# Low-rank attention, id-sorted gated layer, and top-one routed feed-forward, with normalisation

A Trainium2 kernel in raw Bass, and a series of changes to it. Each change is traced through the code, then its result is given.

The kernel runs softmax attention over four sequences, normalises the rows and scatters them into `scr1`, from which they are reloaded as `T` = 11 tiles of 128 rows. Each tile passes through a gated layer: the tensor engine runs `tx`, `up`, `th` and `down`, the scalar engine copies and applies SiLU, and the vector engine multiplies in `hidden` and, except for the tiles in `ADDED_BY_PE`, sums in `residual`. For each group of tiles `choose` picks an expert per row, `rank` counts rows in the PSUM view `pR`, `place` turns the counts into slots, and the Pool engine scatters the rows into `scr2`. The rows come back as expert blocks and go through four quarters of a feed-forward layer, whose result is normalised and scattered to `out`. Each engine runs its own queue, and counting semaphores such as `y_done`, `y_read`, `mask_ready` and `r_done` order the queues.

## The inputs

The reference program's inputs, by name, type and shape:

~~~text
x: float32 [4, 256, 256]
itok_BxS_13_99985: int32 [4, 256]
ctx_2048: float32 [4, 256, 256]
L0_attn_Wq: float32 [64, 256]
L0_attn_Wk: float32 [64, 256]
L0_attn_Wv: float32 [256, 256]
L0_attn_Wo: float32 [256, 256]
L0_ffn_Wr: float32 [256, 4]
L0_ffn_br: float32 [4]
L0_ffn_Wg: float32 [4, 256, 1024]
L0_ffn_Wu: float32 [4, 256, 1024]
L0_ffn_Wd: float32 [4, 1024, 256]
~~~

## The kernel

This version passes the check below. Parts that the changes do not touch are left out, as marked.

~~~python
from contextlib import ExitStack
import numpy as np
import concourse.bass as bass
from concourse import mybir
ALU = mybir.AluOpType
ACT = mybir.ActivationFunctionType
AX = mybir.AxisListType
F32 = mybir.dt.float32
F32R = mybir.dt.float32r
BF16 = mybir.dt.bfloat16
I32 = mybir.dt.int32
P = 128
D = 256
DK = D // P
BATCH, SEQ = 4, 256
TOKENS = BATCH * SEQ
CHUNKS = TOKENS // P
RANK = 64
E = 4
VOCAB = 12500
PER_EXPERT = VOCAB // E
F = 1024
NQ = 4
FQ = F // NQ
T = (TOKENS + E * (P - 1)) // P
EPS = 1e-5
FAR = float(1 << 20)
LOG, TOK, ROW = D, D + E, 264
XL = D + E
QKW = DK * 2 * RANK
REGION = TOKENS
BLOCKS2 = E * (REGION // P) + 1
PIECE = 512
GU = DK * 2 * FQ
CHUNK = GU + (FQ // P) * D
SLOTS = 3
CW = E + D + E
EARLY = 3
LATE = T - EARLY
SORTED = BATCH - 1
ROUTED = 7
WHOLE1 = -(-(TOKENS - E * (P - 1)) // P)
BLOCKS = E * CHUNKS
GROUPS = [(0, 3), (3, 5), (5, 7), (7, 9), (9, 11)]
ADDED_BY_PE = (T - 2, T - 1)
GROUP_OF = {t: n for n, (a, b) in enumerate(GROUPS) for t in range(a, b)}
GROUP_ENDING = {b - 1: n for n, (a, b) in enumerate(GROUPS)}
def route_kernel(nc, aw, xT_in, x_in, ids_in, wr_in, br_in, ctx_in, ctxn_in, wffn_in, out):
    scr1 = nc.dram_tensor("x1_sorted", (T * P, ROW), F32).ap()
    scr2 = nc.dram_tensor("x2_sorted", (BLOCKS2 * P, ROW), F32).ap()
    with ExitStack() as ctx:
        def sb(name, shape, dt=F32):
            return ctx.enter_context(nc.sbuf_tensor(name, shape, dt))
        def sem(name):
            return ctx.enter_context(nc.semaphore(name))
# ... lines 56 to 64 left out
        hid = sb("hid", [P, 2, FQ])
        ones_f = sb("ones_f", [P, P])
        wrc = sb("wrc", [P, DK, E])
        br_all = sb("br_all", [P, E])
        logit = sb("logit", [P, T, E])
        nmr = sb("nmr", [P, 2])
        mv2 = sb("mv2", [P, T, 2])
        ve2 = sb("ve2", [P, T])
        nm2 = sb("nm2", [P, T])
        rstd2 = sb("rstd2", [P, T])
        nmr2 = sb("nmr2", [P, T])
        padrow = sb("padrow", [P, ROW])
        ident = sb("ident", [P, P])
        below = sb("below", [P, P], BF16)
        ones = sb("ones", [P, P], BF16)
# ... lines 80 to 136 left out
        def carve(n):
            cut[0] += n
            return arena[:, cut[0] - n:cut[0]]
# ... lines 140 to 143 left out
        woT = awt[:, 768:768 + DK * D].rearrange("p (k n) -> p k n", k=DK)
        wvo = carve(DK * D).rearrange("p (k n) -> p k n", k=DK)
        zt = carve(2 * 2 * D).rearrange("p (b c d) -> p b c d", b=2, c=2)
        at = carve(2 * 2 * SEQ).rearrange("p (b i j) -> p b i j", b=2, i=2)
        aT = carve(2 * 2 * SEQ).rearrange("p (b j i) -> p b j i", b=2, j=2)
        qk = carve(2 * 2 * SEQ).rearrange("p (b w i) -> p b w i", b=2, w=2)[0:RANK]
        acc = arena[:, 0:T * D].rearrange("p (t d) -> p t d", t=T)
        is_slot = arena[:, T * D:T * D + T * BLOCKS].rearrange("p (t j) -> p t j", t=T)
        HALF = E * CHUNK
        CTXN, CTX = E * DK * D, E * DK * CW
        phase2 = w_hi[:, HALF + CTXN:HALF + CTXN + CTX + 4 * D].bitcast(F32)
        ctx_f = phase2[:, 0:CTX]
        ctx4 = ctx_f.rearrange("p (e k n) -> p e k n", e=E, k=DK)
# ... lines 157 to 159 left out
        def x2s(t, part):
            o = t * 2 * D + part * D
            return xr[:, o:o + D]
        bank = [ctx.enter_context(nc.psum_tensor(f"bank{i}", [P, 512], F32)) for i in range(8)]
        pQK, pZ, pS, pT, pR1, pW = bank[0], bank[1], bank[2:4], bank[4], bank[6], bank[7]
        pO = [bank[5], bank[7]]
        pX, pG, pH, pY = [bank[0], bank[7]], [bank[1], bank[5]], bank[2], [bank[3], bank[4]]
        pR = bank[6][:, 0:(T + 2) * (E + 1)].rearrange("p (t e) -> p t e", e=E + 1)
        pWrSum, pBr, pM = bank[5][:, 0:E], bank[5][:, 8:8 + E], pR1[:, 160:160 + E * DK * E]
        fX = [bank[0], bank[7]]
        fA, fH, fY = [bank[1], bank[5]], [bank[2], bank[6]], [bank[3], bank[4]]
        d_aqk, d_avo, d_xT0, d_xT, d_x, d_ids, d_wr = (
            sem(n) for n in ("d_aqk", "d_avo", "d_xT0", "d_xT", "d_x", "d_ids", "d_wr"))
        d_init1, d_init2 = sem("d_init1"), sem("d_init2")
        d_chunk = [sem(f"d_chunk{i}") for i in range(SLOTS)]
        d_rows = [sem(f"d_rows{t}") for t in range(T)]
# ... lines 176 to 188 left out
        silu_done, h_done, ht_done, hhi_done, hlo_done = (
            sem(n) for n in ("silu_done", "h_done", "ht_done", "hhi_done", "hlo_done"))
        y_done, y_read = sem("y_done"), sem("y_read")
        d_ctxn = sem("d_ctxn")
        br_done, wrc_ready, m_done, router = (
            sem(n) for n in ("br_done", "wrc_ready", "m_done", "router"))
        aggr_ready, x1_copied, h1_copied = sem("aggr_ready"), sem("x1_copied"), sem("h1_copied")
        aggr2_ready, rstd2_ready, nmr2_ready, nm2_ready = (
            sem(n) for n in ("aggr2_ready", "rstd2_ready", "nmr2_ready", "nm2_ready"))
        pool_step, valid_step, valid_ready = sem("pool_step"), sem("valid_step"), sem("valid_ready")
        y_evicted = sem("y_evicted")
        nrs_ready, shift2_ready = sem("nrs_ready"), sem("shift2_ready")
        x2_ready, nmr_ready = sem("x2_ready"), sem("nmr_ready")
        mask_ready, r_done, slot_ready = (sem(n) for n in ("mask_ready", "r_done", "slot_ready"))
        tables, row_table = sem("tables"), sem("row_table")
        lexp_done, topw_ready = sem("lexp_done"), sem("topw_ready")
        out_ready = sem("out_ready")
        LN1, LN3 = 0, CHUNKS
        PIECES = CHUNK // PIECE
        def pieces_to(n):
            return n * PIECES
        def piece_list(n):
            got = []
# ... lines 212 to 215 left out
            return got
        all_pieces = [(n, i) + p for n in range(NQ * E) for i, p in enumerate(piece_list(n))]
        Q_PIECES = E * PIECES
        ACT_SPLITS = [2, 1, 3, 2, 2, 2]
        POOL_SPLITS = [4, 0, 0, 0, 8]
        assert sum(ACT_SPLITS) == sum(POOL_SPLITS) == Q_PIECES
        share = [0, 1, 1, 2, 1, 2, 1, 2, 1, 1, 0]
        assert sum(share) == Q_PIECES and len(share) == T
        def quarter_pieces(q, t):
            a = q * Q_PIECES + sum(share[:t])
            return range(a, a + share[t])
        CONSTS = 23
        items = [(q, t) for q in range(NQ) for t in range(T)]
        block = ctx.enter_context(nc.Block())
        @block.sync
        def _(sp):
            xT_rows = xT_in.rearrange("p (k n) -> p k n", k=DK)
            def load_chunk(n):
                if n >= SLOTS:
                    sp.wait_ge(split_lo, pieces_to(n - SLOTS + 1))
                sp.dma_start(stage[:, n % SLOTS, :], wffn_in[n]).then_inc(d_chunk[n % SLOTS], 16)
# ... lines 237 to 240 left out
            load_chunk(0)
            sp.dma_start(buf[:, 0:CHUNKS, 0:D], x_in.rearrange("p (c d) -> p c d", c=CHUNKS)).then_inc(d_x, 16)
            sp.wait_ge(pad_ready, 1)
            sp.dma_start(scr1[WHOLE1 * P:T * P, :].rearrange("(p r) c -> p r c", p=P),
                         padrow[:].unsqueeze(1).broadcast_to([P, T - WHOLE1, ROW])).then_inc(d_init1, 16)
            load_chunk(1)
            sp.dma_start(ctxn, ctxn_in.rearrange("p (e k f) -> p e k f", e=E, k=DK)).then_inc(d_ctxn, 16)
            load_chunk(2)
            sp.dma_start(ctx4[:, :, :, E:E + D], ctx_in.rearrange("p (e k d) -> p e k d", e=E, k=DK)).then_inc(d_ctx, 16)
# ... lines 250 to 253 left out
            def sorted_rows(t):
                sp.dma_start(rows[:, t, :], scr1[t * P:(t + 1) * P, :]).then_inc(d_rows[t], 16)
# ... lines 256 to 265 left out
            def first_row(t):
                return sp.value_load(row2[0:1, t:t + 1], min_val=0, max_val=(BLOCKS2 - 1) * P)
            def routed_row(t, r):
                sp.dma_start(rows[:, t, :], scr2[bass.ds(r, P), :]).then_inc(d_rows[t], 16)
# ... lines 270 to 285 left out
        def _(pool):
            def const(ins):
                ins.then_inc(consts, 1)
                const.n += 1
# ... lines 290 to 328 left out
            def split(k):
                _, _, src, hi, lo = all_pieces[k]
                pool.wait_ge(split_hi, k + 1)
                g.tensor_tensor(out=lo, in0=src, in1=hi.bitcast(F32), op=ALU.subtract).then_inc(split_lo, 1)
            def root(n, buf, i):
                pool.wait_ge(var_ready, n + 1)
                g.tensor_tensor(out=rstd[:, buf, i:i + 1], in0=mv[:, buf, i, 1:2], in1=mhalf[:, 0:1],
                                op=ALU.pow).then_inc(rstd_ready, 1)
            def scatter1(c):
                pool.wait_ge(row_ready, c + 1)
                g.indirect_dma_start(out=scr1, out_offset=bass.IndirectOffsetOnAxis(ap=slot1[:, c:c + 1], axis=0),
                                     in_=buf[:, c, :], in_offset=None, bounds_check=T * P - 1,
                                     oob_is_err=False).then_inc(d_scat1[c // (2 * SORTED)], 16)
            done = 0
            for _ in range(POOL_SPLITS[0]):
                split(done)
                done += 1
            pool.wait_ge(route1, 1)
            pool.wait_ge(d_init1, 16)
            for b in range(BATCH):
                for i in range(2):
# ... lines 350 to 356 left out
            def validity():
                for t in range(T):
                    pool.wait_ge(d_rows[t], 16)
                g.tensor_copy(buf[:, :, TOK], rows[:, :, TOK]).then_inc(valid_step, 1)
                g.tensor_scalar(out=valid[:], in0=rows[:, :, TOK], scalar1=float(TOKENS), scalar2=None,
                                op0=ALU.is_lt).then_inc(valid_step, 1)
                pool.wait_ge(valid_step, 2)
                g.tensor_tensor(out=prio2[:], in0=prio[:].unsqueeze(1).broadcast_to([P, T, E]),
                                in1=valid[:].unsqueeze(2).broadcast_to([P, T, E]), op=ALU.mult).then_inc(valid_ready, 1)
            def root2(n):
                a, b = GROUPS[n]
                pool.wait_ge(aggr2_ready, n + 1)
                g.tensor_scalar(out=ve2[:, a:b], in0=mv2[:, a:b, 1], scalar1=EPS, scalar2=None,
                                op0=ALU.add).then_inc(pool_step, 1)
                pool.wait_ge(pool_step, n + 1)
                g.tensor_tensor(out=rstd2[:, a:b], in0=ve2[:, a:b], in1=mhalf[:, a:b],
                                op=ALU.pow).then_inc(rstd2_ready, 1)
                if b > ROUTED:
                    return
                g.tensor_scalar(out=nm2[:, a:b], in0=mv2[:, a:b, 0], scalar1=-1.0, scalar2=None,
                                op0=ALU.mult).then_inc(nm2_ready, 1)
                pool.wait_ge(rstd2_ready, n + 1)
                pool.wait_ge(nm2_ready, n + 1)
                g.tensor_tensor(out=nmr2[:, a:b], in0=nm2[:, a:b], in1=rstd2[:, a:b],
                                op=ALU.mult).then_inc(nmr2_ready, 1)
            def scatter2(t):
                pool.wait_ge(slot_ready, GROUP_OF[t] + 1)
                pool.wait_ge(x2_ready, t + 1)
                g.indirect_dma_start(out=scr2, out_offset=bass.IndirectOffsetOnAxis(ap=slot2[:, t:t + 1], axis=0),
                                     in_=buf[:, t, :], in_offset=None, bounds_check=E * REGION - 1,
                                     oob_is_err=False).then_inc(d_scat2[t // ROUTED], 16)
            validity()
            root2(0)
            root2(1)
            pool.wait_ge(d_init2, 32)
            for t in range(0, 3):
                scatter2(t)
# ... lines 394 to 406 left out
            for t in range(T):
                if t + 1 < T:
                    root(LN3 + t + 1, (t + 1) % 2, 0)
                pool.wait_ge(out_ready, t + 1)
                g.indirect_dma_start(out=out, out_offset=bass.IndirectOffsetOnAxis(ap=outidx[:, t:t + 1], axis=0),
                                     in_=buf[:, t, 0:D], in_offset=None, bounds_check=TOKENS - 1,
                                     oob_is_err=False).then_inc(d_out, 16)
        @block.tensor
        def _(pe):
            mm, tr = nc.tensor.matmul, nc.tensor.transpose
            def split_mm(dst, xhi, xlo, whi, wlo, start, stop):
                mm(dst, xhi, whi, start=start, stop=False)
                mm(dst, xhi, wlo, start=False, stop=False)
                return mm(dst, xlo, whi, start=False, stop=stop)
            idle_rhs = ones[:].unsqueeze(1).broadcast_to([P, 4, P])
            def idle_products(n):
                for _ in range(n):
                    mm(bank[2][:, :].rearrange("p (a b) -> p a b", a=4), ones[:], idle_rhs, start=True, stop=True)
# ... lines 425 to 447 left out
            mm(pR1[:, 64:64 + E], ones[:], m1cum[:, CHUNKS, :], start=True, stop=True)
            mm(pR1[:, 72:72 + E], ones[:], m1cum[:, 2 * SORTED, :], start=True, stop=True).then_inc(r1_done, 1)
            pe.wait_ge(d_wr, 32)
            for k in range(DK):
                mm(pWrSum, ones_f[:], wr[:, k, :], start=k == 0, stop=k == DK - 1)
            mm(pBr, one_row[:], br[:], start=True, stop=True).then_inc(br_done, 1)
            def ctx_router():
                pe.wait_ge(d_ctxn, 16)
                pe.wait_ge(wrc_ready, 1)
                pe.wait_ge(route1, 1)
                for e in range(E):
                    for f in range(DK):
                        o = (e * DK + f) * E
                        for k in range(DK):
                            last = mm(pM[:, o:o + E], ctxn[:, e, k, f * P:(f + 1) * P], wrc[:, k, :],
                                      start=k == 0, stop=k == DK - 1)
                last.then_inc(m_done, 1)
            def z_of(b):
                pe.wait_ge(wvo_copied, 1)
                if b >= 1:
                    pe.wait_ge(z_copied, b)
                for i in range(2):
                    for k in range(DK):
                        o = b * SEQ + i * P
                        last = mm(pZ[:, i * D:(i + 1) * D], xT[:, k, o:o + P], wvo[:, k, :],
                                  start=k == 0, stop=k == DK - 1)
                last.then_inc(z_done, 1)
            def scores(b):
                pe.wait_ge(qk_copied, 2 * (b + 1))
                if b >= 2:
                    pe.wait_ge(exp_done, 2 * (b - 1))
                for i in range(2):
                    last = mm(pS[b % 2][:, i * SEQ:(i + 1) * SEQ], qk[:, b % 2, 0, i * P:(i + 1) * P],
                              qk[:, b % 2, 1, :], start=True, stop=True)
                last.then_inc(s_done, 1)
# ... lines 483 to 511 left out
                    qk_of(b + 2)
                mix(b)
                if b + 2 < BATCH:
                    z_of(b + 2)
                    scores(b + 2)
            ctx_router()
            offs = {}
            def ctx_off(t):
                offs[t] = pe.value_load(off1[0:1, t:t + 1], min_val=0, max_val=(E - 1) * DK * CW)
                return offs[t]
            def tx(t):
                pe.wait_ge(d_rows[t], 16)
                if t >= 2:
                    pe.wait_ge(x1_copied, t - 1)
                for k in range(DK):
                    last = tr(pX[t % 2][:, k * P:(k + 1) * P], rows[:, t, k * P:(k + 1) * P], ident[:])
                last.then_inc(x_done, 1)
            def up(t):
                off = ctx_off(t)
                pe.wait_ge(x1_copied, t + 1)
                if t >= 2:
                    pe.wait_ge(h_done, t - 1)
                for k in range(DK):
                    last = mm(pG[t % 2][:, 0:E + D], x1T[t % 2][:, k * P:(k + 1) * P], ctx_f[:, bass.ds(off + k * CW, E + D)],
                              start=k == 0, stop=k == DK - 1)
                last.then_inc(g_done, 1)
            def th(t):
                pe.wait_ge(h_done, t + 1)
                if t >= 1:
                    pe.wait_ge(h1_copied, t)
                for k in range(DK):
                    last = tr(pH[:, k * P:(k + 1) * P], hid[:, t % 2, k * P:(k + 1) * P], ident[:])
                last.then_inc(ht_done, 1)
            def down(t):
                if t >= 2:
                    pe.wait_ge(y_read, t - 1)
                if t in ADDED_BY_PE:
                    pe.wait_ge(silu_done, t + 1)
                    mm(pY[t % 2][:, 0:D + E], ident[:], rows[:, t, 0:XL], start=True, stop=False)
                pe.wait_ge(h1_copied, t + 1)
                off = offs.pop(t)
                for k in range(DK):
                    last = mm(pY[t % 2][:, 0:D + E], h1T[t % 2][:, k * P:(k + 1) * P],
                              ctx_f[:, bass.ds(off + (k * CW + E), D + E)],
                              start=k == 0 and t not in ADDED_BY_PE, stop=k == DK - 1)
                last.then_inc(y_done, 1)
            def rank(n):
                a, b = GROUPS[n]
                pe.wait_ge(mask_ready, n + 1)
                mm(pR[:, a:b, :], below[:], m2[:, a:b, :], start=False, stop=False, skip_group_check=True)
                for s in range(a, b):
                    end = T + 2 if s < ROUTED else T + 1
                    last = mm(pR[:, s + 1:end, :], ones[:], m2[:, s:s + 1, :].broadcast_to([P, end - s - 1, E + 1]),
                              start=False, stop=s == T - 1, skip_group_check=True)
                last.then_inc(r_done, 1)
            pe.wait_ge(d_ctx, 16)
            pe.wait_ge(router, 2)
            pe.wait_ge(tables, 1)
            pe.wait_ge(route1, 1)
            mm(pR[:, :, :], ones[:], base8[:], start=True, stop=False, skip_group_check=True)
            pe.wait_ge(o_read, CHUNKS)
            idle_products(4)
            tx(0)
            for i in range(T + 2):
                if i == EARLY:
                    th(i - 1)
                    down(i - 2)
                    tx(i)
                    tx(i + 1)
                    up(i)
                else:
                    if i + 1 < T and i + 1 != EARLY:
                        tx(i + 1)
                    if i < T:
                        up(i)
                    if 1 <= i <= T:
                        th(i - 1)
                    if i == 10:
                        rank(2)
                    if 2 <= i:
                        down(i - 2)
                    if i == 6:
                        rank(0)
                    if i == 8:
                        rank(1)
            idle_products(10)
            rank(3)
            idle_products(4)
            rank(4)
            def ftx(t):
                pe.wait_ge(d_rows[t], 32)
                if t >= 2:
                    pe.wait_ge(xlo_done, t - 1)
                for k in range(DK):
                    last = tr(fX[t % 2][:, k * P:(k + 1) * P], rows[:, t, k * P:(k + 1) * P], ident[:])
                last.then_inc(x_done, 1)
            def w_off(j):
                t = items[j][1]
                offs[j] = pe.value_load(off2[0:1, t:t + 1], min_val=0, max_val=(E - 1) * CHUNK)
                return offs[j]
            def fup(j):
                q, t = items[j]
                off = w_off(j)
                if t == 0:
                    pe.wait_ge(split_lo, (q + 1) * Q_PIECES)
                if q == 0:
                    pe.wait_ge(xlo_done, t + 1)
                if j >= 2:
                    pe.wait_ge(h_done, T + j - 1)
                for k in range(DK):
                    w = bass.ds(off + ((q % 2) * E * CHUNK + k * 2 * FQ), 2 * FQ)
                    last = split_mm(fA[j % 2][:, :], x2s(t, 0)[:, k * P:(k + 1) * P], x2s(t, 1)[:, k * P:(k + 1) * P],
                                    w_hi[:, w], w_lo[:, w], k == 0, k == DK - 1)
                last.then_inc(g_done, 1)
            def fth(j):
                pe.wait_ge(h_done, T + j + 1)
                if j >= 2:
                    pe.wait_ge(hlo_done, j - 1)
                for k in range(FQ // P):
                    last = tr(fH[j % 2][:, k * P:(k + 1) * P], hid[:, (T + j) % 2, k * P:(k + 1) * P], ident[:])
                last.then_inc(ht_done, 1)
            def fdown(j):
                q, t = items[j]
                pe.wait_ge(hlo_done, j + 1)
                if j >= 2:
                    pe.wait_ge(y_read, T + j - 1)
                b = j % 2
                off = offs.pop(j)
                for k in range(FQ // P):
                    w = bass.ds(off + ((q % 2) * E * CHUNK + GU + k * D), D)
                    last = split_mm(fY[j % 2][:, 0:D], hT[:, b, 0, k * P:(k + 1) * P], hT[:, b, 1, k * P:(k + 1) * P],
                                    w_hi[:, w], w_lo[:, w], k == 0, k == FQ // P - 1)
                last.then_inc(y_done, 1)
            pe.wait_ge(tables, 2)
            ftx(0)
            for i in range(len(items) + 2):
                if i == EARLY:
                    fth(i - 1)
                    fdown(i - 2)
                    pe.wait_ge(tables, 3)
                    ftx(i)
                    ftx(i + 1)
                    fup(i)
                else:
                    if i + 1 < T and i + 1 != EARLY:
                        ftx(i + 1)
                    if i < len(items):
                        fup(i)
                    if 1 <= i <= len(items):
                        fth(i - 1)
                    if i >= 2:
                        fdown(i - 2)
        @block.scalar
        def _(act):
# ... lines 666 to 669 left out
            def copy_qk(b):
                act.wait_ge(qk_done, b + 1)
                if b >= 2:
                    act.wait_ge(s_done, b - 1)
                for w in range(2):
                    a(qk[:, b % 2, w, :], pQK[w * RANK:(w + 1) * RANK, 0:SEQ], ACT.Copy).then_inc(qk_copied, 1)
            def copy_z(b):
                act.wait_ge(z_done, b + 1)
                if b >= 2:
                    act.wait_ge(o_done, 2 * (b - 1))
                a(zt[:, b % 2, :, :].rearrange("p c d -> p (c d)"), pZ[:, :], ACT.Copy).then_inc(z_copied, 1)
            def exps(b):
                act.wait_ge(negmax_ready, b + 1)
# ... lines 683 to 687 left out
            def split(k):
                n, _, src, hi, _ = all_pieces[k]
                act.wait_ge(d_chunk[n % SLOTS], 16 * (n // SLOTS + 1))
                if n >= E:
                    act.wait_ge(y_done, T + (n // E - 1) * T)
                a(hi, src, ACT.Copy).then_inc(split_hi, 1)
            act.wait_ge(consts, CONSTS)
            a(gate[:, 0, 0:1], ones_f[:, 0:1], ACT.Exp)
            done = [0]
            def splits(n):
                for _ in range(n):
                    split(done[0])
                    done[0] += 1
# ... lines 701 to 707 left out
            for b in range(BATCH):
                act.wait_ge(t_done, b + 1)
                if b >= 2:
                    act.wait_ge(o_done, 2 * (b - 1))
                a(aT[:, b % 2, :, :].rearrange("p j i -> p (j i)"), pT[:, :], ACT.Copy).then_inc(aT_copied, 1)
                if b + 1 < BATCH:
                    exps(b + 1)
# ... lines 715 to 717 left out
                if b + 2 < BATCH:
                    copy_z(b + 2)
            assert done[0] == Q_PIECES
            a(gate[:, 0, 0:1], ones_f[:, 0:1], ACT.Silu)
            act.wait_ge(wrc_ready, 1)
            a(ctx4[:, :, :, 0:E], wrc[:].unsqueeze(1).broadcast_to([P, E, DK, E]), ACT.Copy).then_inc(router, 1)
            act.wait_ge(m_done, 1)
            a(ctx4[:, :, :, E + D:CW], pM.rearrange("p (e k n) -> p e k n", e=E, k=DK), ACT.Copy).then_inc(router, 1)
            def x1copy(t):
                act.wait_ge(x_done, t + 1)
                if t >= 2:
                    act.wait_ge(g_done, t - 1)
                a(x1T[t % 2], pX[t % 2][:, 0:D], ACT.Copy).then_inc(x1_copied, 1)
            def silu(t):
                act.wait_ge(g_done, t + 1)
                if t >= 2:
                    act.wait_ge(h_done, t - 1)
                a(rows[:, t, LOG:LOG + E], pG[t % 2][:, 0:E], ACT.Copy)
                a(gate[:, t % 2, :], pG[t % 2][:, E:E + D], ACT.Silu).then_inc(silu_done, 1)
            def h1copy(t):
                act.wait_ge(ht_done, t + 1)
                if t >= 2:
                    act.wait_ge(y_done, t - 1)
                a(h1T[t % 2], pH[:, 0:D], ACT.Copy).then_inc(h1_copied, 1)
            def norm2(t):
                if t < ROUTED:
                    act.wait_ge(nmr2_ready, GROUP_OF[t] + 1)
                else:
                    act.wait_ge(shift2_ready, t - ROUTED + 1)
                a(buf[:, t, 0:D], buf[:, t, 0:D], ACT.Identity, bias=nmr2[:, t:t + 1],
                  scale=rstd2[:, t:t + 1]).then_inc(x2_ready, 1)
            def shift2(n):
                s, e = GROUPS[n]
                act.wait_ge(rstd2_ready, n + 1)
                a(nrs2[:, s:e], rstd2[:, s:e], ACT.Copy, scale=-1.0).then_inc(nrs_ready, 1)
                act.wait_ge(nrs_ready, n - GROUP_OF[ROUTED] + 1)
                for t in range(s, e):
                    a(nmr2[:, t:t + 1], mv2[:, t, 0:1], ACT.Identity, scale=nrs2[:, t:t + 1]).then_inc(shift2_ready, 1)
            def evict(t):
                act.wait_ge(y_done, t + 1)
                a(buf[:, t, 0:XL], pY[t % 2][:, 0:XL], ACT.Copy).then_inc(y_evicted, 1)
            NORMS_AT = {6: (0, 1), 7: (2,), 8: (3, 4), 10: (5, 6)}
            x1copy(0)
            for i in range(T + 1):
                if i == EARLY:
                    h1copy(i - 1)
                    x1copy(i)
                    x1copy(i + 1)
                    silu(i)
                else:
                    if i + 1 < T and i + 1 != EARLY:
                        x1copy(i + 1)
                    if i < T:
                        silu(i)
                    if 1 <= i:
                        h1copy(i - 1)
                for t in NORMS_AT.get(i, ()):
                    norm2(t)
            for t in ADDED_BY_PE:
                evict(t)
            for n in range(GROUP_OF[ROUTED], len(GROUPS)):
                shift2(n)
                for t in range(*GROUPS[n]):
                    norm2(t)
            def fxhi(t):
                act.wait_ge(x_done, T + t + 1)
                a(x2s(t, 0), fX[t % 2][:, 0:D], ACT.Copy).then_inc(xhi_done, 1)
            def fsilu(j):
                act.wait_ge(g_done, T + j + 1)
                act.wait_ge(h_done, T + j - 1)
                a(gate[:, (T + j) % 2, :], fA[j % 2][:, 0:FQ], ACT.Silu).then_inc(silu_done, 1)
            def fhhi(j):
                act.wait_ge(ht_done, T + j + 1)
                act.wait_ge(y_done, T + j - 1)
                a(hT[:, j % 2, 0, :], fH[j % 2][:, 0:FQ], ACT.Copy).then_inc(hhi_done, 1)
            def norm_row(t):
                act.wait_ge(nmr_ready, t + 1)
                a(buf[:, t, 0:D], buf[:, t, 0:D], ACT.Identity, bias=nmr[:, t % 2:t % 2 + 1],
                  scale=rstd[:, t % 2, 0:1]).then_inc(out_ready, 1)
            fxhi(0)
            for i in range(len(items) + 4):
# ... lines 799 to 821 left out
        def _(dve):
            v = nc.vector
            steps = [0]
            def step(ins):
                steps[0] += 1
                ins.then_inc(dve_step, 1)
                dve.wait_ge(dve_step, steps[0])
            def per_block(counts):
                return counts.unsqueeze(2).broadcast_to([P, E, CHUNKS])
            def by_expert(row):
                return row.rearrange("p (e c) -> p e c", e=E)
            def running(out, flags):
                step(v.tensor_tensor_scan(out=out, data0=ones32[:, 0:flags.shape[1]], data1=flags, initial=0.0,
                                          op0=ALU.mult, op1=ALU.add))
            def early_flags(counts):
                step(v.tensor_tensor(out=by_expert(whole[:]), in0=per_block(counts), in1=ends[:], op=ALU.is_ge))
                running(nth[:], whole[:])
            def early_chosen():
                step(v.scalar_tensor_tensor(out=flags[:, 0, :], in0=nth[:], scalar=float(EARLY), in1=whole[:],
                                            op0=ALU.is_le, op1=ALU.mult))
# ... lines 842 to 863 left out
            def maxes(b):
                dve.wait_ge(s_done, b + 1)
                v.tensor_reduce(out=negmax[:, b % 2, :], in_=pS[b % 2][:, :].rearrange("p (i j) -> p i j", i=2),
                                axis=AX.X, op=ALU.max, negate=True).then_inc(negmax_ready, 1)
# ... lines 868 to 901 left out
            def inverse_sums(b):
                dve.wait_ge(exp_done, 2 * (b + 1))
                step(v.reciprocal(rinv[:, b % 2, :], esum[:, b % 2, :]))
            def variance_eps(buf, i):
                return v.scalar_tensor_tensor(out=mv[:, buf, i, 1:2], in0=mv[:, buf, i, 1:2], scalar=EPS,
                                              in1=ones_f[:, 0:1], op0=ALU.add, op1=ALU.mult)
            def row_moments(b, i):
# ... lines 909 to 911 left out
                v.scalar_tensor_tensor(out=row, in0=pO[i][:, 0:D], scalar=rinv[:, b % 2, i:i + 1],
                                       in1=row, op0=ALU.mult, op1=ALU.add).then_inc(o_read, 1)
                dve.wait_ge(o_read, c + 1)
                step(v.bn_stats(stats[:, i, :], row))
                step(v.bn_aggr(mv[:, b % 2, i, :], stats[:, i, :]))
                variance_eps(b % 2, i).then_inc(var_ready, 1)
            def row_norm(b, i):
                dve.wait_ge(rstd_ready, LN1 + 2 * b + i + 1)
                row = buf[:, 2 * b + i, 0:D]
                v.scalar_tensor_tensor(out=row, in0=row, scalar=mv[:, b % 2, i, 0:1],
                                       in1=rstd[:, b % 2, i:i + 1].broadcast_to([P, D]),
                                       op0=ALU.subtract, op1=ALU.mult).then_inc(row_ready, 1)
            dve.wait_ge(d_x, 16)
            for b in range(BATCH):
# ... lines 926 to 932 left out
            def hidden(t):
                dve.wait_ge(silu_done, t + 1)
                if t >= 2:
                    dve.wait_ge(ht_done, t - 1)
                v.tensor_tensor(out=hid[:, t % 2, :], in0=pG[t % 2][:, E:E + D], in1=gate[:, t % 2, :],
                                op=ALU.mult).then_inc(h_done, 1)
            def residual(t):
                if t in ADDED_BY_PE:
                    dve.wait_ge(y_evicted, t - ADDED_BY_PE[0] + 1)
                    v.bn_stats(stats[:, t % 2, :], buf[:, t, 0:D]).then_inc(y_read, 1)
                    dve.wait_ge(y_read, t + 1)
                else:
                    dve.wait_ge(y_done, t + 1)
                    v.tensor_tensor(out=buf[:, t, 0:XL], in0=pY[t % 2][:, 0:XL], in1=rows[:, t, 0:XL],
                                    op=ALU.add).then_inc(y_read, 1)
                    dve.wait_ge(y_read, t + 1)
                    step(v.bn_stats(stats[:, t % 2, :], buf[:, t, 0:D]))
                last = v.bn_aggr(mv2[:, t, :], stats[:, t % 2, :])
                if t in GROUP_ENDING:
                    last.then_inc(aggr2_ready, 1)
            def choose(n):
                a, b = GROUPS[n]
                w = b - a
                lm = buf[:, a:b, LOG:LOG + E]
                if n == 0:
                    dve.wait_ge(valid_ready, 1)
                dve.wait_ge(rstd2_ready, n + 1)
                step(v.tensor_tensor(out=logit[:, a:b, :], in0=lm,
                                     in1=rstd2[:, a:b].unsqueeze(2).broadcast_to([P, w, E]), op=ALU.mult))
                step(v.tensor_tensor(out=logit[:, a:b, :], in0=logit[:, a:b, :],
                                     in1=br_all[:].unsqueeze(1).broadcast_to([P, w, E]), op=ALU.add))
                step(v.tensor_reduce(out=lmax[:, a:b], in_=logit[:, a:b, :], axis=AX.X, op=ALU.max))
                step(v.tensor_tensor(out=lm, in0=logit[:, a:b, :],
                                     in1=lmax[:, a:b].unsqueeze(2).broadcast_to([P, w, E]), op=ALU.subtract))
                step(v.scalar_tensor_tensor(out=lw[:, a:b, 0:E], in0=lm, scalar=0.0, in1=prio2[:, a:b, :],
                                            op0=ALU.is_ge, op1=ALU.mult))
                step(v.tensor_reduce(out=lwmax[:, a:b], in_=lw[:, a:b, :], axis=AX.X, op=ALU.max))
                v.tensor_tensor(out=m2[:, a:b, :], in0=lw[:, a:b, :],
                                in1=lwmax[:, a:b].unsqueeze(2).broadcast_to([P, w, E + 1]),
                                op=ALU.is_equal).then_inc(mask_ready, 1)
            def place(n):
                a, b = GROUPS[n]
                dve.wait_ge(mask_ready, n + 1)
                dve.wait_ge(r_done, n + 1)
                step(v.tensor_tensor(out=pos2[:, a:b, :], in0=pR[:, a:b, :], in1=m2[:, a:b, :], op=ALU.mult))
                with nc.allow_low_precision(reason="row numbers below 2^21, exact in the sum's fp32"):
                    v.tensor_reduce(out=slot2[:, a:b], in_=pos2[:, a:b, :], axis=AX.X, op=ALU.add).then_inc(slot_ready, 1)
            def row_tables(a, b):
# ... lines 981 to 984 left out
                v.scalar_tensor_tensor(out=row2[:, a:b], in0=block_no[:, a:b], scalar=float(P), in1=ones_f[:, 0:w],
                                       op0=ALU.mult, op1=ALU.mult).then_inc(row_table, 1)
                step(v.tensor_tensor(out=past[:, a:b, :], in0=block_no[:, a:b].unsqueeze(2).broadcast_to([P, w, E - 1]),
                                     in1=expert_from[:].unsqueeze(1).broadcast_to([P, w, E - 1]), op=ALU.is_ge))
                step(v.tensor_reduce(out=expert[:, a:b], in_=past[:, a:b, :], axis=AX.X, op=ALU.add))
                v.scalar_tensor_tensor(out=off2[:, a:b], in0=expert[:, a:b], scalar=float(CHUNK), in1=ones_f[:, 0:w],
                                       op0=ALU.mult, op1=ALU.mult).then_inc(tables, 1)
            def early_tables():
                dve.wait_ge(r_done, GROUP_OF[ROUTED - 1] + 1)
                early_flags(pR[:, T + 1, 0:E])
                row_tables(0, EARLY)
                early_chosen()
            def late_tables():
                step(v.tensor_tensor(out=by_expert(whole[:]), in0=per_block(pR[:, T, 0:E]), in1=begins[:], op=ALU.is_gt))
                step(v.tensor_tensor(out=whole[:], in0=whole[:], in1=flags[:, 0, :], op=ALU.subtract))
                running(nth[:], whole[:])
                row_tables(EARLY, T)
            def fxlo(t):
                dve.wait_ge(xhi_done, t + 1)
                v.tensor_tensor(out=x2s(t, 1), in0=fX[t % 2][:, 0:D], in1=x2s(t, 0).bitcast(F32),
                                op=ALU.subtract).then_inc(xlo_done, 1)
            for i in range(T):
                if i == EARLY:
                    residual(i - 2)
                hidden(i)
                if i == 5:
                    choose(0)
                if i == 7:
                    place(0)
                    choose(1)
                if i == 9:
                    place(1)
                    choose(2)
                if i == 10:
                    place(2)
                    residual(i - 3)
                if i >= 2 and i != EARLY and i != 9:
                    residual(i - 2)
            early_tables()
            residual(9)
            residual(10)
            choose(3)
            place(3)
            choose(4)
            place(4)
            fxlo(0)
            fxlo(1)
            late_tables()
            def fhidden(j):
                dve.wait_ge(silu_done, T + j + 1)
                dve.wait_ge(ht_done, T + j - 1)
                v.tensor_tensor(out=hid[:, (T + j) % 2, :], in0=fA[j % 2][:, FQ:2 * FQ], in1=gate[:, (T + j) % 2, :],
                                op=ALU.mult).then_inc(h_done, 1)
            def fhlo(j):
                dve.wait_ge(hhi_done, j + 1)
                v.tensor_tensor(out=hT[:, j % 2, 1, :], in0=fH[j % 2][:, 0:FQ],
                                in1=hT[:, j % 2, 0, :].bitcast(F32), op=ALU.subtract).then_inc(hlo_done, 1)
            def fsum(j):
                q, t = items[j]
                dve.wait_ge(y_done, T + j + 1)
                if q == 0:
                    v.tensor_copy(acc[:, t, :], fY[j % 2][:, 0:D]).then_inc(y_read, 1)
                elif q < NQ - 1:
                    v.tensor_tensor(out=acc[:, t, :], in0=fY[j % 2][:, 0:D], in1=acc[:, t, :],
                                    op=ALU.add).then_inc(y_read, 1)
                if q == NQ - 2:
                    dve.wait_ge(y_read, T + j + 1)
                    step(v.scalar_tensor_tensor(out=acc[:, t, :], in0=acc[:, t, :], scalar=topw[:, t:t + 1],
                                                in1=rows[:, t, 0:D], op0=ALU.mult, op1=ALU.add))
            def gates():
                dve.wait_ge(lexp_done, 1)
                step(v.reduce_sum(lsum[:], lexp[:], AX.X))
                step(v.reciprocal(topw[:], lsum[:]))
                step(v.tensor_copy(outidx[:], rows[:, :, TOK]))
            def finish(t):
                dve.wait_ge(y_done, T + len(items) - T + t + 1)
                r = buf[:, t, 0:D]
                v.scalar_tensor_tensor(out=r, in0=fY[(len(items) - T + t) % 2][:, 0:D], scalar=topw[:, t:t + 1],
                                       in1=acc[:, t, :], op0=ALU.mult, op1=ALU.add).then_inc(y_read, 1)
                dve.wait_ge(y_read, len(items) + t + 1)
                step(v.bn_stats(stats[:, t % 2, :], r))
                step(v.bn_aggr(mv[:, t % 2, 0, :], stats[:, t % 2, :]))
                variance_eps(t % 2, 0).then_inc(var_ready, 1)
            def finish_norm(t):
                dve.wait_ge(rstd_ready, LN3 + t + 1)
                if t >= 2:
                    dve.wait_ge(out_ready, t - 1)
                v.scalar_tensor_tensor(out=nmr[:, t % 2:t % 2 + 1], in0=mv[:, t % 2, 0, 0:1], scalar=-1.0,
                                       in1=rstd[:, t % 2, 0:1], op0=ALU.mult, op1=ALU.mult).then_inc(nmr_ready, 1)
# ... lines 1074 to 1094 left out
def kernel(**inputs):
    import concourse.bacc as bacc
    from concourse.bass_utils import run_bass_kernel_spmd
    def rows_first(a, k):
        n = a.shape[-1]
        return np.ascontiguousarray(a.reshape(k, P, n).transpose(1, 0, 2).reshape(P, k * n))
# ... lines 1101 to 1125 left out
    args = [nc.dram_tensor(n, a.shape, mybir.dt.from_np(a.dtype), kind="ExternalInput").ap() for n, a in arrays.items()]
    out = nc.dram_tensor("out_tokens", (TOKENS, D), F32, kind="ExternalOutput").ap()
# ... lines 1128 to 1131 left out
~~~

## The check

Each version is built for the chip and then run in the instruction-level simulator with its race detector on. The run must end, and the outputs must be finite and agree with the reference within bounds. A version can fail by a data race (a PSUM bank conflict among them), a semaphore race, a deadlock, NaN or inf, wrong values, a read of memory that it has not written, or a refusal by the build. The simulator fills memory that was never written with NaN and refuses most reads of bytes that still belong to an earlier tile.

## Change 1, to the kernel above

~~~diff
--- before.py
+++ after.py
@@ -945,8 +945,8 @@
                     dve.wait_ge(y_done, t + 1)
                     v.tensor_tensor(out=buf[:, t, 0:XL], in0=pY[t % 2][:, 0:XL], in1=rows[:, t, 0:XL],
                                     op=ALU.add).then_inc(y_read, 1)
-                    dve.wait_ge(y_read, t + 1)
-                    step(v.bn_stats(stats[:, t % 2, :], buf[:, t, 0:D]))
+                dve.wait_ge(y_read, t + 1)
+                step(v.bn_stats(stats[:, t % 2, :], buf[:, t, 0:D]))
                 last = v.bn_aggr(mv2[:, t, :], stats[:, t % 2, :])
                 if t in GROUP_ENDING:
                     last.then_inc(aggr2_ready, 1)
~~~

The change takes the wait on `y_read` and the stepped `bn_stats` out of the `else` branch of `residual`, so tiles in `ADDED_BY_PE` run them after their own branch as well. Two things are to be checked: whether `y_read` rises exactly once per tile, as `down` and `fdown` count it, and whether both writes of `stats[:, t % 2, :]` are ordered before `bn_aggr` reads it.

For tiles 9 and 10 the branch `if t in ADDED_BY_PE:` issues one `bn_stats` with `.then_inc(y_read, 1)`; the other nine tiles raise `y_read` in their `tensor_tensor`. The `bn_stats` that now follows for every tile goes through `step`, whose only increment is `ins.then_inc(dve_step, 1)`. Eleven tiles therefore give `y_read` 11. `down(t)` waits for `t - 1` and `fdown(j)` for `T + j - 1`, and both still count one per tile.

In `residual(9)` the first `bn_stats` stands behind the wait for `y_evicted` at 1, so `buf` holds the evicted row. The engine then waits for `y_read` at 10, which that instruction raises on completion, so the second write of `stats[:, 1, :]` starts after the first has ended. `step` waits for the second one before `bn_aggr` is issued, and tile 10 does the same in `stats[:, 0, :]`.

The extra read of `buf` is also covered. `norm2` overwrites these rows only behind `rstd2_ready` at 5, which rests on the `aggr2_ready` raised by tile 10's `bn_aggr`.

Verdict: it passes the check.

Result: the version passed the check.

## Change 2, to the kernel above

This one passes the check and is taken as given; a later change starts from it.

~~~diff
--- before.py
+++ after.py
@@ -1004,30 +1004,32 @@
                 v.tensor_tensor(out=x2s(t, 1), in0=fX[t % 2][:, 0:D], in1=x2s(t, 0).bitcast(F32),
                                 op=ALU.subtract).then_inc(xlo_done, 1)
             for i in range(T):
-                if i == EARLY:
-                    residual(i - 2)
                 hidden(i)
-                if i == 5:
-                    choose(0)
                 if i == 7:
-                    place(0)
+                    residual(5)
                     choose(1)
-                if i == 9:
-                    place(1)
+                elif i == 9:
+                    residual(7)
                     choose(2)
-                if i == 10:
-                    place(2)
-                    residual(i - 3)
-                if i >= 2 and i != EARLY and i != 9:
-                    residual(i - 2)
+                else:
+                    if i == 10:
+                        place(2)
+                    if i >= 2:
+                        residual(i - 2)
+                    if i == 5:
+                        choose(0)
+                    if i == 6:
+                        place(0)
+                    if i == 8:
+                        place(1)
             early_tables()
             residual(9)
             residual(10)
             choose(3)
             place(3)
             choose(4)
+            fxlo(0)
             place(4)
-            fxlo(0)
             fxlo(1)
             late_tables()
             def fhidden(j):
~~~

## Change 3, on top of change 1

~~~diff
--- before.py
+++ after.py
@@ -196,7 +196,6 @@
         aggr2_ready, rstd2_ready, nmr2_ready, nm2_ready = (
             sem(n) for n in ("aggr2_ready", "rstd2_ready", "nmr2_ready", "nm2_ready"))
         pool_step, valid_step, valid_ready = sem("pool_step"), sem("valid_step"), sem("valid_ready")
-        y_evicted = sem("y_evicted")
         nrs_ready, shift2_ready = sem("nrs_ready"), sem("shift2_ready")
         x2_ready, nmr_ready = sem("x2_ready"), sem("nmr_ready")
         mask_ready, r_done, slot_ready = (sem(n) for n in ("mask_ready", "r_done", "slot_ready"))
@@ -755,7 +754,7 @@
                     a(nmr2[:, t:t + 1], mv2[:, t, 0:1], ACT.Identity, scale=nrs2[:, t:t + 1]).then_inc(shift2_ready, 1)
             def evict(t):
                 act.wait_ge(y_done, t + 1)
-                a(buf[:, t, 0:XL], pY[t % 2][:, 0:XL], ACT.Copy).then_inc(y_evicted, 1)
+                a(buf[:, t, 0:XL], pY[t % 2][:, 0:XL], ACT.Copy).then_inc(y_read, 1)
             NORMS_AT = {6: (0, 1), 7: (2,), 8: (3, 4), 10: (5, 6)}
             x1copy(0)
             for i in range(T + 1):
@@ -937,11 +936,7 @@
                 v.tensor_tensor(out=hid[:, t % 2, :], in0=pG[t % 2][:, E:E + D], in1=gate[:, t % 2, :],
                                 op=ALU.mult).then_inc(h_done, 1)
             def residual(t):
-                if t in ADDED_BY_PE:
-                    dve.wait_ge(y_evicted, t - ADDED_BY_PE[0] + 1)
-                    v.bn_stats(stats[:, t % 2, :], buf[:, t, 0:D]).then_inc(y_read, 1)
-                    dve.wait_ge(y_read, t + 1)
-                else:
+                if t not in ADDED_BY_PE:
                     dve.wait_ge(y_done, t + 1)
                     v.tensor_tensor(out=buf[:, t, 0:XL], in0=pY[t % 2][:, 0:XL], in1=rows[:, t, 0:XL],
                                     op=ALU.add).then_inc(y_read, 1)
~~~

The change removes `y_evicted`: `evict` on the scalar engine now increments `y_read` itself, and `residual` waits on `y_read` alone for tiles in `ADDED_BY_PE`. Two things are to be checked: whether `residual(9)` and `residual(10)` read `buf` only after `evict` wrote it, and whether `y_read` reaches 9 only after `residual(8)` has read the `pY[0]` that `down(10)` overwrites.

`residual(0)` to `residual(8)` add nine to `y_read` on the vector engine; `evict(9)` and `evict(10)` add one each on the scalar engine, a strict FIFO by the Trainium skill's TensorE page. `residual(9)` waits for 10 and `residual(10)` for 11. Nine vector increments cannot make 10, so `evict(9)` has finished by then, and 11 takes both. Those reads of `buf` follow the writes.

`residual(8)` issues its add with `.then_inc(y_read, 1)` and then waits for `y_read` at 9 before `bn_stats`. `evict(9)` waits only for `y_done` at 10, which `down(9)` raises, and `down(9)` waits for `y_read` at 8, complete with `residual(7)`. No line puts `evict(9)` behind `residual(8)`.

From 8, `evict(9)` can therefore make the count 9 while the add of tile 8 is unfinished. The vector engine's wait passes, and `bn_stats` can read `buf[:, 8, 0:D]` too soon. The same 9 lets `down(10)` overwrite `pY[0]` under that add. The value 9 has two unordered producers.

Verdict: it fails with a semaphore race.

Result: the version failed with a semaphore race.

~~~text
SemaphoreRace: Activation (I-4186) increments semaphore 163:y_read from 9 to 10 and is not ordered after DVE (I-4955)'s wait for it >= 9, which can be met by DVE (I-4953) (incremented it to 9) and also by this update: on hardware the wait may pass after either.
~~~

## Change 4, on top of change 2

~~~diff
--- before.py
+++ after.py
@@ -68,6 +68,7 @@
         br_all = sb("br_all", [P, E])
         logit = sb("logit", [P, T, E])
         nmr = sb("nmr", [P, 2])
+        nm = sb("nm", [P, 2])
         mv2 = sb("mv2", [P, T, 2])
         ve2 = sb("ve2", [P, T])
         nm2 = sb("nm2", [P, T])
@@ -371,14 +372,6 @@
                 pool.wait_ge(pool_step, n + 1)
                 g.tensor_tensor(out=rstd2[:, a:b], in0=ve2[:, a:b], in1=mhalf[:, a:b],
                                 op=ALU.pow).then_inc(rstd2_ready, 1)
-                if b > ROUTED:
-                    return
-                g.tensor_scalar(out=nm2[:, a:b], in0=mv2[:, a:b, 0], scalar1=-1.0, scalar2=None,
-                                op0=ALU.mult).then_inc(nm2_ready, 1)
-                pool.wait_ge(rstd2_ready, n + 1)
-                pool.wait_ge(nm2_ready, n + 1)
-                g.tensor_tensor(out=nmr2[:, a:b], in0=nm2[:, a:b], in1=rstd2[:, a:b],
-                                op=ALU.mult).then_inc(nmr2_ready, 1)
             def scatter2(t):
                 pool.wait_ge(slot_ready, GROUP_OF[t] + 1)
                 pool.wait_ge(x2_ready, t + 1)
@@ -527,7 +520,7 @@
                     last = tr(pX[t % 2][:, k * P:(k + 1) * P], rows[:, t, k * P:(k + 1) * P], ident[:])
                 last.then_inc(x_done, 1)
             def up(t):
-                off = ctx_off(t)
+                off = offs[t]
                 pe.wait_ge(x1_copied, t + 1)
                 if t >= 2:
                     pe.wait_ge(h_done, t - 1)
@@ -535,6 +528,8 @@
                     last = mm(pG[t % 2][:, 0:E + D], x1T[t % 2][:, k * P:(k + 1) * P], ctx_f[:, bass.ds(off + k * CW, E + D)],
                               start=k == 0, stop=k == DK - 1)
                 last.then_inc(g_done, 1)
+                if t + 1 < T:
+                    ctx_off(t + 1)
             def th(t):
                 pe.wait_ge(h_done, t + 1)
                 if t >= 1:
@@ -570,34 +565,29 @@
             pe.wait_ge(route1, 1)
             mm(pR[:, :, :], ones[:], base8[:], start=True, stop=False, skip_group_check=True)
             pe.wait_ge(o_read, CHUNKS)
-            idle_products(4)
+            ctx_off(0)
+            idle_products(2)
             tx(0)
             for i in range(T + 2):
-                if i == EARLY:
+                if i + 1 < EARLY or EARLY < i + 1 < T:
+                    tx(i + 1)
+                if i < T:
+                    up(i)
+                if i + 1 == EARLY:
+                    tx(i + 1)
+                if 1 <= i <= T:
                     th(i - 1)
+                if i == 7:
+                    rank(0)
+                if i == 9:
+                    rank(1)
+                if 2 <= i:
                     down(i - 2)
-                    tx(i)
-                    tx(i + 1)
-                    up(i)
-                else:
-                    if i + 1 < T and i + 1 != EARLY:
-                        tx(i + 1)
-                    if i < T:
-                        up(i)
-                    if 1 <= i <= T:
-                        th(i - 1)
-                    if i == 10:
-                        rank(2)
-                    if 2 <= i:
-                        down(i - 2)
-                    if i == 6:
-                        rank(0)
-                    if i == 8:
-                        rank(1)
-            idle_products(10)
+                if i == 10:
+                    rank(2)
+            idle_products(8)
             rank(3)
-            idle_products(4)
-            rank(4)
+            idle_products(3)
             def ftx(t):
                 pe.wait_ge(d_rows[t], 32)
                 if t >= 2:
@@ -644,6 +634,7 @@
                 last.then_inc(y_done, 1)
             pe.wait_ge(tables, 2)
             ftx(0)
+            rank(4)
             for i in range(len(items) + 2):
                 if i == EARLY:
                     fth(i - 1)
@@ -740,37 +731,33 @@
                     act.wait_ge(y_done, t - 1)
                 a(h1T[t % 2], pH[:, 0:D], ACT.Copy).then_inc(h1_copied, 1)
             def norm2(t):
-                if t < ROUTED:
-                    act.wait_ge(nmr2_ready, GROUP_OF[t] + 1)
-                else:
-                    act.wait_ge(shift2_ready, t - ROUTED + 1)
+                act.wait_ge(shift2_ready, t + 1)
                 a(buf[:, t, 0:D], buf[:, t, 0:D], ACT.Identity, bias=nmr2[:, t:t + 1],
                   scale=rstd2[:, t:t + 1]).then_inc(x2_ready, 1)
             def shift2(n):
                 s, e = GROUPS[n]
                 act.wait_ge(rstd2_ready, n + 1)
                 a(nrs2[:, s:e], rstd2[:, s:e], ACT.Copy, scale=-1.0).then_inc(nrs_ready, 1)
-                act.wait_ge(nrs_ready, n - GROUP_OF[ROUTED] + 1)
+                act.wait_ge(nrs_ready, n + 1)
                 for t in range(s, e):
                     a(nmr2[:, t:t + 1], mv2[:, t, 0:1], ACT.Identity, scale=nrs2[:, t:t + 1]).then_inc(shift2_ready, 1)
             def evict(t):
                 act.wait_ge(y_done, t + 1)
                 a(buf[:, t, 0:XL], pY[t % 2][:, 0:XL], ACT.Copy).then_inc(y_evicted, 1)
-            NORMS_AT = {6: (0, 1), 7: (2,), 8: (3, 4), 10: (5, 6)}
+            SHIFT_AT = {6: 0, 9: 1, 10: 2}
+            NORMS_AT = {7: (0, 1), 8: (2,), 9: (3, 4), 10: (5, 6)}
             x1copy(0)
             for i in range(T + 1):
-                if i == EARLY:
+                if i + 1 < EARLY or EARLY < i + 1 < T:
+                    x1copy(i + 1)
+                if i < T:
+                    silu(i)
+                if i + 1 == EARLY:
+                    x1copy(i + 1)
+                if 1 <= i:
                     h1copy(i - 1)
-                    x1copy(i)
-                    x1copy(i + 1)
-                    silu(i)
-                else:
-                    if i + 1 < T and i + 1 != EARLY:
-                        x1copy(i + 1)
-                    if i < T:
-                        silu(i)
-                    if 1 <= i:
-                        h1copy(i - 1)
+                if i in SHIFT_AT:
+                    shift2(SHIFT_AT[i])
                 for t in NORMS_AT.get(i, ()):
                     norm2(t)
             for t in ADDED_BY_PE:
~~~

The change computes `nmr2` for all groups in `shift2` on the scalar engine, loads context offsets one tile ahead, and reorders the tensor and scalar loops, with `rank(4)` after `ftx(0)`. Two things are to be checked: whether `ftx(0)` can complete without anything that awaits `rank(4)`, and whether `nrs_ready` and `shift2_ready` counts reach each `norm2` with its own tile's `nmr2` written.

The tensor queue now holds `pe.wait_ge(tables, 2)`, `ftx(0)`, `rank(4)`. `rank(4)` raises `r_done` to 5, and the line that waits for 5 is in `place(4)`. In the version it starts from, the vector engine already runs `fxlo(0)` ahead of `place(4)`, and `fxlo(0)` needs `fxhi(0)`, which needs `ftx(0)`; tile 0's rows already had to arrive without `place(4)`. `tables` at 2 comes from `early_tables`, and `fxhi(0)` stands behind norms that rest on `residual(10)`. `rank(4)` itself awaits `mask_ready` at 5 from `choose(4)`, issued before `fxlo(0)`. The order `choose(4)`, `ftx(0)`, `fxlo(0)`, `rank(4)`, `place(4)` closes no circle. `rank(0)` at `i` 7 stands behind `th(6)`, whose `hidden(6)` the vector engine issues before `place(0)`, and `rank(1)` at 9 stands behind `th(8)`, whose `hidden(8)` it issues before `place(1)`.

`shift2` runs for groups 0, 1, 2 at `i` 6, 9, 10 and for 3, 4 after the loop. Each call adds one to `nrs_ready`, so `n + 1` means its own `nrs2` slice is written. `shift2_ready` rises once per tile in tile order, to 3, 5, 7, 9, 11, so `t + 1` means `nmr2[:, t:t + 1]` is written. `norm2` calls at 7, 8, 9 and 10 each follow their group's `shift2`.

Verdict: it passes the check.

Result: the version passed the check.
